# A change to a kernel

A Trainium2 kernel in raw Bass. Each change is traced through the code before it is run; then its result is given, and at the end why.

## The kernel

This version passes the check below. Parts that the changes do not touch are left out, as marked.

~~~python
import functools
from contextlib import ExitStack
import concourse.bass as bass
from concourse import mybir
F32 = mybir.dt.float32
U32 = mybir.dt.uint32
ALU = mybir.AluOpType
ACT = mybir.ActivationFunctionType
AX = mybir.AxisListType
B, T, C = 4, 512, 256
H, HS = 4, 64
L = 32
TILES = T // L
CH = 2
SLABS = TILES // CH
BLK = CH * B
NT = BLK * L
UN = CH * H
GR = 2 * H
SL = CH * L
E, HID, G = 8, 512, 16
# ... lines 22 to 41 stand in the diff
def turns():
    steps = [(step[:step.index(":")], int(step[step.index(":") + 1:])) for step in ORDER]
    least, most = min(ahead for _, ahead in steps), max(ahead for _, ahead in steps)
    for turn in range(-most, SLABS - least):
# ... lines 46 to 52 stand in the diff
            return ctx.enter_context(nc.semaphore(name))
        at = [0]
        WORDS = 52000
        arena = ctx.enter_context(nc.sbuf_tensor("arena", [128, WORDS], F32))
        def carve(*dims):
            n = 1
            for d in dims:
                n *= d
            flat = arena[:, at[0]:at[0] + n]
            at[0] += n
            assert at[0] <= WORDS, at[0]
            if len(dims) == 1:
                return flat
# ... lines 66 to 72 stand in the diff
            cst[name] = carve(width)
        all_consts = arena[:, consts_at:at[0]]
        mixed_by = {name: cst["mixes"][:, 2 * k:2 * k + 2] for k, name in enumerate(MIXES)}
        head_of = {name: cst["headed"][:, 2 * k:2 * k + 2] for k, name in enumerate(HEADED)}
        less_k_a, less_mean, vmean, less_least, lifted_least = carve(2), carve(CH), carve(UN), carve(1), carve(1)
# ... lines 78 to 86 stand in the diff
        ident = cst["ident"]
        shared = at[0]
# ... lines 89 to 92 left out
        xn = carve(CH, C)
        xT = carve(2, CH + 1, B * L)
        xx = carve(2, NT).rearrange("p a (b t) -> p a b t", b=BLK)
# ... lines 96 to 98 left out
        invp, kP, bP = (carve(GR * SL) for _ in range(3))
        prod = [carve(2, B, SL + 1) for _ in range(2)]
        ar = [carve(2, CH, B, 2 * L) for _ in range(2)]
        state = carve(B, 2, HS)
        v, v2nd, vgate, sig_w, gate, rtv = (carve(CH, C) for _ in range(6))
        vsum, rt = carve(UN), carve(UN)
        vc, gw, qg = ([carve(CH, C) for _ in range(2)] for _ in range(3))
# ... lines 106 to 109 left out
        w_s, sa = carve(C), carve(C)
        ysq, yn, z = carve(CH, C), carve(CH, C), carve(CH, C)
# ... lines 112 to 156 stand in the diff
            if n > 0:
                engine.wait_ge(s[name], n if most is None else min(n, most))
# ... lines 159 to 168 left out
        def flat(x):
            return x.rearrange("p a b -> p (a b)")
# ... lines 171 to 173 left out
        def _(sp):
            sp.dma_start(bias_rows, tok_bias[:, :]).then_inc(s["bias_in"], 16)
            sp.dma_start(all_consts, consts[:, :]).then_inc(s["consts_in"], 16)
            sp.dma_start(w_sb["k"], W[1]).then_inc(s["wk_in"], 16)
            sp.dma_start(w_sb["r"], W[0]).then_inc(s["wr_in"], 16)
            sp.dma_start(w_sb["v"], W[2]).then_inc(s["weights_in"], 16)
            for dst, src in ((v1_sb, v1), (w1_sb, w1), (a1_sb, a1), (g1_sb, g1)):
                sp.dma_start(dst, src[:, :, :]).then_inc(s["weights_in"], 16)
            for dst, src, rows in ((w2_sb, w2, 65), (a2_sb, a2, 128), (v2_sb, v2, 33), (g2_sb, g2, 128)):
# ... lines 183 to 227 stand in the diff
            pool.dma_start(ids, tokens[:, :]).then_inc(s["ids_in"], 16)
            pool.wait_ge(s["ids_in"], 16)
            for t in range(TILES):
                pool.indirect_dma_start(out=res[:, t, :], out_offset=None, in_=table[:, :],
                                        in_offset=bass.IndirectOffsetOnAxis(ap=ids[:, t:t + 1], axis=0)
# ... lines 233 to 235 left out
            def emit(step, i):
                n, par = i + 1, i % 2
                if step == "F.stats":
                    pool.wait_ge(s["biased"], n)
                    rows = res[:, i * CH:(i + 1) * CH, :]
# ... lines 241 to 255 left out
                elif step == "P.q":
# ... lines 257 to 261 left out
                    pool.wait_ge(s["g_ok"], n)
                    P.tensor_tensor(qg[par], rtv, gate, ALU.mult)
                elif step == "O.yn":
                    pool.wait_ge(s["yn_ok"], n)
                    P.tensor_tensor(yn, yn, gw[par], ALU.mult).then_inc(s["yg_ok"], 1)
                    pool.wait_ge(s["yg_ok"], n)
# ... lines 268 to 285 stand in the diff
            A.preload_act_table_set("natural_log_exp_and_others")
            act.wait_ge(s["zeroed"], 2)
            act.wait_ge(s["consts_in"], 16)
            def emit(step, i):
# ... lines 290 to 382 left out
                elif step == "Q.A1":
                    act.wait_ge(s["sa_ps"], 2 * i + 2)
                    A.copy(sa, ps[:, 4, C:2 * C]).then_inc(s["sa_ok"], 1)
                elif step == "O.sq":
                    act.wait_ge(s["y_ps"], 2 * i + 2)
                    A.activation(flat(ysq), ps[:, 5, :], ACT.Square).then_inc(s["ysq_ok"], 1)
                elif step == "O.red":
                    act.wait_ge(s["yvar_ok"], n)
# ... lines 391 to 413 stand in the diff
                if q >= 2:
                    act.wait_ge(s["h_ps"], q - 1)
                nc.scalar.copy(x_sT[b], ps[:, b, 0:256].rearrange("p (a t) -> p a t", a=2)).then_inc(s["xsT_ok"], 1)
            def gelu_h(q):
                act.wait_ge(s["pre_ok"], q + 1)
                nc.scalar.activation(hT[q % 2], h_pre[q % 2], ACT.Gelu).then_inc(s["act_ok"], 1)
# ... lines 420 to 422 left out
            for q in range(SORTED):
                if q + 2 < SORTED:
                    copy_x(q + 2)
                if q + 1 < SORTED:
                    gelu_h(q + 1)
        @block.vector
# ... lines 429 to 434 stand in the diff
            V.memset(less_least, -KEY_LEAST)
            V.memset(lifted_least, KEY_LEAST * 2 ** LIFT)
# ... lines 437 to 456 left out
            def emit(step, i):
# ... lines 458 to 572 left out
                elif step == "O.red":
                    dve.wait_ge(s["ysq_ok"], n)
                    V.reduce_sum(yvar, per_unit(ysq), axis=AX.X).then_inc(s["yvar_ok"], 1)
                elif step == "O.yn":
                    dve.wait_ge(s["yrs_ok"], n)
                    V.scalar_tensor_tensor(out=per_unit(yn), in0=ps[:, 5, :].rearrange("p (u x) -> p u x", u=UN), scalar=1.0,
                                           in1=yrs.unsqueeze(2).broadcast_to([128, UN, HS]), op0=ALU.mult, op1=ALU.mult).then_inc(s["yn_ok"], 1)
                elif step == "O.add":
                    dve.wait_ge(s["res_ok"], n)
# ... lines 582 to 647 stand in the diff
            V.tensor_tensor_scan(end_e, ones_sb[:, 0:E], tiles_e, 0.0, ALU.mult, ALU.add).then_inc(s["route"], 1)
            dve.wait_ge(s["route"], routed("end"))
            V.tensor_tensor(base_e, end_e, tiles_e, ALU.subtract).then_inc(s["route"], 1)
            V.tensor_tensor(passed, end_e.unsqueeze(1).broadcast_to([128, SORTED, E]),
                            cst["tile_no"].unsqueeze(2).broadcast_to([128, SORTED, E]), ALU.is_le).then_inc(s["route"], 1)
            dve.wait_ge(s["route"], routed("base"))
            V.scalar_tensor_tensor(out=start_t, in0=base_e.unsqueeze(2).broadcast_to([128, E, TILES]), scalar=128.0, in1=start_t,
                                   op0=ALU.mult, op1=ALU.add).then_inc(s["route"], 1)
            dve.wait_ge(s["route"], routed("start2"))
            V.tensor_tensor(place_e, ps[:, 4, 0:128].rearrange("p (t e) -> p t e", e=E), start_t.rearrange("p e t -> p t e"),
                            ALU.add).then_inc(s["route"], 1)
            dve.wait_ge(s["route"], routed("place"))
            V.tensor_tensor(place_e, place_e, onehot, ALU.mult).then_inc(s["route"], 1)
# ... lines 661 to 668 stand in the diff
            dve.wait_ge(s["route"], routed("owner2"))
# ... lines 670 to 687 stand in the diff
                V.tensor_tensor(h_pre[b], ps[:, 2 + b, :].rearrange("p (m t) -> p m t", m=HC),
# ... lines 689 to 707 stand in the diff
            pe.wait_ge(s["zeroed"], 1)
            mul = functools.partial(nc.tensor.matmul, skip_group_check=True)
            tri_1 = cst["tri"].rearrange("p (b x) -> p b x", b=B)[:, :, 0:L]
            r_k_of = cst["r_k_of"]
            def headed(w, src, bank):
# ... lines 713 to 730 left out
            def emit(step, i):
# ... lines 732 to 746 left out
                elif step == "P.r":
# ... lines 748 to 751 left out
                    headed(w_sb["r"], mix[1], 2).then_inc(s["r_ps"], 1)
                elif step == "P.v":
                    if i == 0:
                        pe.wait_ge(s["weights_in"], 16 * 10)
                    pe.wait_ge(s["mix_ok"], 6 * i + 3)
                    by_token(w_sb["v"], mix[2], 3).then_inc(s["v_ps"], 1)
                elif step == "P.lv":
                    for kt in range(2):
                        last = mul(ps[0:32, 0, 0:NT], v1_sb[:, kt, :], mix[2][:, kt, :], start=kt == 0, stop=kt == 1)
                    last.then_inc(s["lv_ps"], 1)
                elif step == "P.lwa":
# ... lines 763 to 1018 left out
                elif step == "O.zT":
                    pe.wait_ge(s["z_ok"], n)
                    for p in range(2):
# ... lines 1022 to 1027 stand in the diff
                    by_token(w_sb["o"], zT, 7).then_inc(s["o_ps"], 1)
# ... lines 1029 to 1084 stand in the diff
                pe.wait_ge(s[f"w1_in{q % WB}"], 16 * (q // WB + 1))
                pe.wait_ge(s["xsT_ok"], q + 1)
                if q >= 2:
                    pe.wait_ge(s["pre_ok"], q - 1)
# ... lines 1089 to 1092 left out
                last.then_inc(s["h_ps"], 1)
            def down_h(q):
                b = q % 2
# ... lines 1096 to 1102 stand in the diff
            pe.wait_ge(s["owner_u"], 1)
            up_x(0)
# ... lines 1105 to 1112 left out
def kernel(**inputs):
# ... lines 1114 to 1117 left out
    P = "L0_attn_"
    def two(w):
        return np.ascontiguousarray(w.reshape(2, 128, -1).transpose(1, 0, 2))
    row = np.arange(128)
# ... lines 1122 to 1130 left out
    made = {
# ... lines 1132 to 1134 left out
        "pairs": strict * (t[:, None] // 2 == col[None, :] // 2).astype(f),
        "eye": (t[:, None] == col[None, :]).astype(f),
        "low": np.concatenate(low, axis=1),
# ... lines 1138 to 1143 stand in the diff
        "r_k_of": np.concatenate([np.block([[heads[2 * h2][:, None], none], [none, heads[2 * h2 + 1][:, None]]]) for h2 in range(2)], axis=1),
        "ln_rows": np.broadcast_to(np.concatenate([a[P + "ln_w"], a[P + "ln_b"]]), (128, 2 * C)),
    }
    arrays = {
        "table": np.ascontiguousarray(a["L0_tok_weight"].T),
        "tokens": np.ascontiguousarray(a["x"].reshape(B, TILES, L).transpose(0, 2, 1).reshape(128, TILES)).view(np.uint32),
        "tok_bias": np.ascontiguousarray(np.broadcast_to(a["L0_tok_bias"], (128, C))),
        "consts": np.ascontiguousarray(np.concatenate([made[name] for name, _ in CONSTS], axis=1)),
        "W": np.stack([two(a[P + "W" + c]) for c in "rkvo"]),
# ... lines 1153 to 1170 stand in the diff
~~~

## The check

Each version is built for the chip and then run in the instruction-level simulator with its race detector on. The run must end, and the outputs must be finite and agree with the reference within bounds. A version can fail by a data race, a semaphore race, a deadlock, NaN or inf, wrong values, a read of memory that it has not written, or a refusal by the build. The simulator fills memory that was never written with NaN and refuses most reads of bytes that still belong to an earlier tile.

## Change 1, to the kernel above

~~~diff
--- before.py
+++ after.py
@@ -22,20 +22,21 @@
 HC = HID // 128
 FT = 4
 FN = FT * 128
-WB = 3
-ROUTE = """wgsq wgsum wgmax wginv lg2 topi topf count scan_t more start tiles end base passed start2 place place2 place3 owner owner2 esum score""".split()
+WB, XB = 3, 4
+ROUTE = """scan_t more start tiles end base passed start2 place place2 place3 place_int slot_int slot base_no of_tile owner owner2 esum score""".split()
 SORTED = TILES + E - 1
 DECAY = -0.6065306597126334
 LIFT, LN2 = 20, 0.6931471805599453
 LN_EPS, GN_EPS, KEY_LEAST = 1e-5, 0.00064, 1e-24
-ORDER = """Q.X0:0 F.xn:2 P.norm:1 O.red:-1 Q.T0:0 P.v:1 Q.X1:0 P.lv:1 Q.T1:0 P.lwa:1 F.xT:2 O.yn:-1 Q.X2:0 P.vga:1 F.xx:2 Q.T2:0
-P.key:1 P.wup:1 Q.W0:0 O.zT:-1 P.lg:1 Q.X3:0 P.cum:1 P.vc:1 P.decay:1 Q.T3:0 P.rt:1 Q.A0:0 P.kP:1 P.ar:1 P.tokk:1
-P.bP:1 Q.S0:0 P.k:2 P.M:1 F.stats:3 F.rstd:3 P.q:1 O.out:-1 Q.W1:0 P.g:1 O.add:-1 Q.A1:0 P.tokb:1 P.masks:1 Q.S1:0
-O.sq:0 P.r:2""".split()
+ORDER = """Q.X0:0 F.xn:2 N.st:-2 P.norm:1 O.red:-1 N.rs:-2 R.T0:0 Q.T0:0 N.lm:-2 P.v:1 N.xn:-2 R.L0:0 Q.X1:0 P.lv:1 R.T1:0 Q.T1:0 P.lwa:1 R.L1:0
+F.xT:2 O.yn:-1 Q.X2:0 P.vga:1 R.T2:0 F.xx:2 Q.T2:0 R.L2:0 P.key:1 P.wup:1 Q.W0:0 O.zT:-1 P.lg:1 Q.X3:0 R.T3:0 P.cum:1 P.vc:1 P.decay:1 Q.T3:0
+P.rt:1 R.L3:0 Q.A0:0 P.kP:1 P.ar:1 P.tokk:1 P.bP:1 Q.S0:0 R.T4:0 P.k:2 P.M:1 F.stats:3 F.rstd:3 P.q:1 O.out:-1 R.L4:0 Q.W1:0 P.g:1 O.add:-1
+R.T5:0 Q.A1:0 P.tokb:1 P.masks:1 Q.S1:0 R.L5:0 O.sq:0 P.r:2 R.T6:-1 R.L6:-1 R.T7:-2 R.L7:-2 E.norm:0 E.turn:0 E.fold:0""".split()
+EARLY = 2
 MIXES = ["x_k", "x_r", "x_v", "x_w", "x_a", "x_g"]
 HEADED = ["k_k", "k_a", "a0"]
 CONSTS = [("ident", 128), ("ones_bd", 128), ("tri", B * SL), ("within", 2 * L), ("pairs", L), ("eye", L), ("low", 4 * L), ("iota", E),
-          ("before", 128), ("tile_rows", TILES), ("tile_no", SORTED), ("mixes", 2 * len(MIXES)), ("headed", 2 * len(HEADED)), ("r_k_of", H),
+          ("before", 128), ("tile_rows", TILES), ("tile_no", SORTED), ("slots", 128), ("row_no", TILES), ("mixes", 2 * len(MIXES)), ("headed", 2 * len(HEADED)), ("r_k_of", H),
           ("ln_rows", 2 * C)]
 def routed(step):
     return ROUTE.index(step) + 1
@@ -46,7 +47,7 @@
         for step, ahead in steps:
             if 0 <= turn + ahead < SLABS:
                 yield step, turn + ahead
-def build(nc, table, tokens, tok_bias, consts, W, w1, w2, a1, a2, v1, v2, g1, g2, w_red, wg, W1, W2, b2, sorted_x, sorted_o, out):
+def build(nc, table, tokens, tok_bias, consts, W, w1, w2, a1, a2, v1, v2, g1, g2, w_red, wg, W1, W2, b2, kept, out):
     ctx = ExitStack()
     with ctx:
         def sem(name):
@@ -66,7 +67,7 @@
             names = "abcdef"[:len(dims)]
             return flat.rearrange(f"p ({' '.join(names)}) -> p {' '.join(names)}",
                                   **{k: d for k, d in zip(names[:-1], dims[:-1])})
-        res = carve(TILES, C)
+        res = xn2 = carve(TILES, C)
         cst = {}
         consts_at = at[0]
         for name, width in CONSTS:
@@ -78,9 +79,9 @@
         ln_w, ln_b = cst["ln_rows"][:, 0:C], cst["ln_rows"][:, C:2 * C]
         stats = carve(CH, 6)
         stats2 = carve(TILES, 6)
-        moments = carve(TILES, 2)
-        stdev = carve(TILES)
-        rstd = carve(TILES)
+        moments, moments2 = carve(CH, 2), carve(TILES, 2)
+        stdev, rstd = carve(CH), carve(CH)
+        stdev2, rstd2, less_mean2 = carve(TILES), carve(TILES), carve(TILES)
         eps_ln, eps_gn, lift = carve(1), carve(1), carve(1)
         ids = carve(TILES).bitcast(U32)
         zero_row = carve(C)
@@ -112,45 +113,43 @@
         yvar, yrs = carve(UN), carve(UN)
         zT = carve(2, NT)
         attn_end = at[0]
+        xT2 = [carve(2, CH * 128) for _ in range(2)]
+        W2_sb = carve(E * HC * C)
+        b2_sb = carve(E * C)
+        wred_sb, wl = carve(2 * 128), carve(2, E)
+        wg_sb, wgn, wgsq, wgT, wgs = carve(G), carve(G), carve(G), carve(E), carve(3)
+        logits, ex, onehot = carve(TILES, E), carve(TILES, E), carve(TILES, E)
+        ones_sb, keep_e = carve(128), carve(E * TILES)
+        top, topf = carve(TILES, E), carve(TILES)
+        topi = carve(TILES, E).bitcast(U32)
         at[0] = shared
-        xn2 = carve(TILES, C)
-        xT2 = carve(2, TILES * 128)
-        red = carve(TILES * 128)
-        logits, ex, onehot, picked = carve(TILES, E), carve(TILES, E), carve(TILES, E), carve(TILES, E)
-        top, topf = carve(TILES, E), carve(TILES, E)
-        topi = carve(TILES, E).bitcast(U32)
         esum, score = carve(TILES), carve(TILES)
-        pickedT = carve(TILES * 128)
-        wred_sb = carve(2, G)
-        wg_sb, wgn, wgsq, wgT = carve(G), carve(G), carve(G), carve(E)
-        wgs = carve(2)
-        b2_sb = carve(C)
-        W1_s = [carve(2 * HID + HC) for _ in range(WB)]
-        W2_sb = carve(E * HC * C)
-        ones_sb = carve(128)
-        keep_e = carve(E * TILES)
-        count, upto_t, start_t = carve(E, TILES), carve(E, TILES), carve(E, TILES)
+        upto_t, start_t = carve(E, TILES), carve(E, TILES)
         more, tiles_e, end_e, base_e = carve(E, TILES), carve(E), carve(E), carve(E)
-        place_e, place_f = carve(TILES, E), carve(TILES)
-        place = carve(TILES).bitcast(U32)
+        place_e, place_f, slot_f, first_f = carve(TILES, E), carve(TILES), carve(TILES), carve(TILES)
+        place_u, slot_u = carve(TILES).bitcast(U32), carve(TILES).bitcast(U32)
         passed, owner_f = carve(SORTED, E), carve(SORTED)
         owner = carve(SORTED).bitcast(U32)
-        x_s = [carve(C) for _ in range(2)]
+        at_slot = carve(TILES, 128)
+        of_tile, wanted = carve(TILES, SORTED), carve(TILES, 2, SORTED)
+        rows_u, row_score = carve(SORTED).bitcast(U32), carve(SORTED)
+        W1_s = [carve(2 * HID + HC) for _ in range(WB)]
+        x_s = [carve(2, C) for _ in range(XB)]
         x_sT = [carve(2, 128) for _ in range(2)]
         h_pre = [carve(HC, 128) for _ in range(2)]
         hT = [carve(HC, 128) for _ in range(2)]
-        o_s = [carve(C) for _ in range(2)]
-        back = carve(TILES, C)
+        o_b, o_s = ([carve(C) for _ in range(2)] for _ in range(2))
         ps = ctx.enter_context(nc.psum_tensor("ps", [128, 8, 512], F32))
         names = """route consts_in bias_in wk_in wr_in weights_in ids_in rows_in0 rows_in1 rows_in zeroed m_half w_half s_half biased res_ok stats1_ok
         mom1_ok sd1_ok rstd1_ok lessm_ok xn_ok xT_ps xT_carry xT_ok xx_ok mix_ok k_ps kk_ok sq_ok r_ps v_ps v_ok lv_ps lv_ok
         vd_ok lwa_ps la_ok vga_ps a_ok t1_ok vg_ok vs_ok v2_ok wup_ps sig_ok lg_ps g_ps g_ok cum_ps invp_ok nrm_ps nmax_ok
         lnk_ok key_ok rk_ok ar_ok rt_ps rt_ok kP_ok bP_ok tokk_ps tokk_ok tokb_ps tokb_ok vsum_ok vmean_ok vc_ok rtv_ok
         rtvb_ok m_ps nb_ok t0_ok u_ok x_ps x_ok t_ps t_ok w_ps w_ok sa_ps sa_ok s_ps y_ps s_ok0 s_sum s_ok1 ysq_ok yvar_ok
-        lny_ok yrs_ok yn_ok yg_ok z_ok zT_ps zT_ok o_ps slab_ok ffn_in stats2_ok mom2_ok sd2_ok rstd2_ok xn2_ok xT2_ps xT2_ok
-        red_ps red_ok wgsd_ok wgn_ok wgT_ps wgT_ok lg2_ps topv_ok onehot_ok dif_ok exp_ok picked_ok pT_ps pT_ok b2_ps b2_ok
-        zero_ok cleared ffn_set wexp_in tot_ps place_u owner_u scattered xs_in0 xs_in1 xsT_ps xsT_ok h_ps pre_ok act_ok w1_in0 w1_in1 w1_in2
-        o2_ps o2_ok o_out0 o_out1 back_in0 back_in1 back_in2 back_in3 final_ok out_done""".split()
+        lny_ok yrs_ok yn_ok yg_ok z_ok zT_ps zT_ok o_ps slab_ok zero_ok ffn_in b2_in w2_in stats2_ok mom2_ok sd2_ok rstd2_ok
+        lessm2_ok xn2_ok wgsq_ok wgsum_ok wgmax_ok wgln_ok wginv_ok wgn_ok wgT_ps wgT_ok wl_ps wl_ok xT2_ps xT2_ok lg2_ps
+        logits_ok topv_ok topi_ok topf_ok onehot_ok dif_ok exp_ok ffn_set trash_in res_kept xn2_kept tot_ps wanted_ok slot_ok lists_ps
+        lists_ok owner_u w1_in0 w1_in1 w1_in2 xs_in0 xs_in1 xs_in2 xs_in3 xsT_ps xsT_ok h_ps pre_ok act_ok o2_ps ob_ok o2_ok
+        o_out0 o_out1""".split()
         s = {n: sem(n) for n in names}
         block = ctx.enter_context(nc.Block())
         def after(engine, name, n, most=None):
@@ -183,45 +182,29 @@
                 sp.dma_start(dst[0:rows, :], src[:, :]).then_inc(s["weights_in"], 16)
             sp.dma_start(w_sb["o"], W[3]).then_inc(s["weights_in"], 16)
             sp.wait_ge(s["zero_ok"], 1)
-            sp.dma_start(sorted_x.rearrange("(q p) c -> p q c", p=128),
-                         zero_row.unsqueeze(1).broadcast_to([128, SORTED, C])).then_inc(s["cleared"], 16)
-            sp.wait_ge(s["slab_ok"], SLABS)
-            sp.dma_start(wred_sb, w_red[:, :, :]).then_inc(s["ffn_in"], 16)
+            sp.dma_start(kept[0:1, :].rearrange("r (w x) -> r w x", w=2), zero_row[0:1, :].unsqueeze(1).broadcast_to([1, 2, C])).then_inc(s["trash_in"], 16)
+            sp.dma_start(wred_sb[0:G, :], w_red[:, :]).then_inc(s["ffn_in"], 16)
             sp.dma_start(wg_sb[0:E, :], wg[:, :]).then_inc(s["ffn_in"], 16)
-            sp.dma_start(b2_sb[0:E, :], b2[:, :]).then_inc(s["ffn_in"], 16)
+            def keep(i):
+                of = kept[1 + i * CH * 128:1 + (i + 1) * CH * 128, :].rearrange("(c p) (w x) -> p c w x", p=128, w=2)
+                sp.wait_ge(s["slab_ok"], i + 1)
+                sp.dma_start(of[:, :, 1, :], res[:, i * CH:(i + 1) * CH, :]).then_inc(s["res_kept"], 16)
+                sp.wait_ge(s["xn2_ok"], i + 1)
+                sp.dma_start(of[:, :, 0, :], xn2[:, i * CH:(i + 1) * CH, :]).then_inc(s["xn2_kept"], 16)
+            keep(0)
             for e in range(E):
-                sp.dma_start(W2_sb[:, e * HC * C:(e + 1) * HC * C], W2[e]).then_inc(s["wexp_in"], 16)
+                sp.dma_start(W2_sb[:, e * HC * C:(e + 1) * HC * C], W2[e]).then_inc(s["w2_in"], 16)
+            sp.dma_start(b2_sb, b2[:, :]).then_inc(s["b2_in"], 16)
+            for i in range(1, SLABS):
+                keep(i)
             def load_w(q):
                 if q >= WB:
                     sp.wait_ge(s["pre_ok"], q - WB + 1)
                 e = sp.value_load(owner[0:1, q:q + 1], min_val=0, max_val=E - 1)
                 sp.dma_start(W1_s[q % WB], W1[bass.ds(e, 1)].rearrange("e p x -> (e p) x")).then_inc(s[f"w1_in{q % WB}"], 16)
-            def load_x(q):
-                if q >= 2:
-                    sp.wait_ge(s["xsT_ps"], q - 1)
-                sp.dma_start(x_s[q % 2], sorted_x[q * 128:(q + 1) * 128, :]).then_inc(s[f"xs_in{q % 2}"], 16)
             sp.wait_ge(s["owner_u"], 1)
-            for q in range(WB):
+            for q in range(SORTED):
                 load_w(q)
-            sp.wait_ge(s["scattered"], 16 * TILES)
-            load_x(0)
-            load_x(1)
-            load_x(2)
-            load_x(3)
-            for q in range(SORTED):
-                if q + 1 + WB < SORTED and q:
-                    load_w(q + 1 + WB)
-                elif not q:
-                    load_w(WB)
-                    load_w(WB + 1)
-                if q + 4 < SORTED:
-                    load_x(q + 4)
-                sp.wait_ge(s["o2_ok"], q + 1)
-                sp.dma_start(sorted_o[q * 128:(q + 1) * 128, :], o_s[q % 2]).then_inc(s[f"o_out{q % 2}"], 16)
-            for t in range(TILES):
-                sp.wait_ge(s["final_ok"], t + 1)
-                sp.dma_start(out[t], res[:, t, :]).then_inc(s["out_done"], 16)
-            sp.wait_ge(s["out_done"], 16 * TILES)
         @block.gpsimd
         def _(pool):
             P = nc.gpsimd
@@ -268,18 +251,23 @@
                     P.tensor_tensor(z, yn, qg[par], ALU.add).then_inc(s["z_ok"], 1)
             for step, i in turns():
                 emit(step, i)
-            pool.wait_ge(s["cleared"], 16)
-            pool.wait_ge(s["place_u"], 1)
-            pool.wait_ge(s["xn2_ok"], TILES)
-            for t in range(TILES):
-                pool.indirect_dma_start(out=sorted_x[:, :], out_offset=bass.IndirectOffsetOnAxis(ap=place[:, t:t + 1], axis=0),
-                                        in_=xn2[:, t, :], in_offset=None).then_inc(s["scattered"], 16)
+            def fetch(q):
+                pool.indirect_dma_start(out=x_s[q % XB].rearrange("p w x -> p (w x)"), out_offset=None, in_=kept[:, :],
+                                        in_offset=bass.IndirectOffsetOnAxis(ap=rows_u[:, q:q + 1], axis=0)
+                                        ).then_inc(s[f"xs_in{q % XB}"], 16)
+            pool.wait_ge(s["trash_in"], 16)
+            pool.wait_ge(s["xn2_kept"], 16 * SLABS)
+            pool.wait_ge(s["lists_ok"], 1)
+            for q in range(XB):
+                fetch(q)
+            for q in range(SORTED):
+                pool.wait_ge(s["o2_ok"], q + 1)
+                if q + XB < SORTED:
+                    fetch(q + XB)
+                pool.indirect_dma_start(out=out[:, :], out_offset=bass.IndirectOffsetOnAxis(ap=rows_u[:, q:q + 1], axis=0),
+                                        in_=o_s[q % 2], in_offset=None).then_inc(s[f"o_out{q % 2}"], 16)
             for b in range(2):
                 pool.wait_ge(s[f"o_out{b}"], 16 * ((SORTED + 1 - b) // 2))
-            for t in range(TILES):
-                pool.indirect_dma_start(out=back[:, t, :], out_offset=None, in_=sorted_o[:, :],
-                                        in_offset=bass.IndirectOffsetOnAxis(ap=place[:, t:t + 1], axis=0)
-                                        ).then_inc(s[f"back_in{t // FT}"], 16)
         @block.scalar
         def _(act):
             A = nc.scalar
@@ -391,23 +379,42 @@
                     A.activation(yrs, yvar, ACT.Ln, scale=1.0 / HS, bias=eps_gn).then_inc(s["lny_ok"], 1)
                     act.wait_ge(s["lny_ok"], n)
                     A.activation(yrs, yrs, ACT.Exp, scale=-0.5).then_inc(s["yrs_ok"], 1)
+                elif step == "N.rs":
+                    rows = slice(i * CH, (i + 1) * CH)
+                    act.wait_ge(s["mom2_ok"], n)
+                    A.activation(stdev2[:, rows], moments2[:, rows, 1], ACT.Ln, bias=eps_ln).then_inc(s["sd2_ok"], 1)
+                    act.wait_ge(s["sd2_ok"], n)
+                    A.activation(rstd2[:, rows], stdev2[:, rows], ACT.Exp, scale=-0.5).then_inc(s["rstd2_ok"], 1)
+                elif step == "N.xn":
+                    act.wait_ge(s["lessm2_ok"], n)
+                    act.wait_ge(s["res_kept"], 16 * n)
+                    for t in range(i * CH, (i + 1) * CH):
+                        last = A.activation(xn2[:, t, :], res[:, t, :], ACT.Identity, scale=rstd2[:, t:t + 1], bias=less_mean2[:, t:t + 1])
+                    last.then_inc(s["xn2_ok"], 1)
+                elif step[:3] == "R.T" and i == SLABS - 1:
+                    j = int(step[3:])
+                    act.wait_ge(s["xT2_ps"], j + 1)
+                    after(act, "lg2_ps", j - 1)
+                    A.copy(flat(xT2[j % 2]), ps[:, j % 2, :]).then_inc(s["xT2_ok"], 1)
+                elif step == "E.norm" and i == EARLY:
+                    act.wait_ge(s["wgmax_ok"], 1)
+                    A.activation(wgs[0:E, 1:2], wgs[0:E, 1:2], ACT.Ln).then_inc(s["wgln_ok"], 1)
+                    act.wait_ge(s["wgln_ok"], 1)
+                    A.activation(wgs[0:E, 2:3], wgs[0:E, 1:2], ACT.Exp, scale=-0.5).then_inc(s["wginv_ok"], 1)
+                elif step == "E.turn" and i == EARLY:
+                    act.wait_ge(s["wgT_ps"], 1)
+                    A.copy(wgT[0:G, :], ps[0:G, 6, C:C + E]).then_inc(s["wgT_ok"], 1)
+                elif step == "E.fold" and i == EARLY:
+                    act.wait_ge(s["wl_ps"], 1)
+                    A.copy(flat(wl), ps[:, 6, C + 16:C + 16 + 2 * E]).then_inc(s["wl_ok"], 1)
                 elif step == "O.zT":
                     act.wait_ge(s["zT_ps"], n)
                     A.copy(flat(zT), ps[:, 7, :]).then_inc(s["zT_ok"], 1)
             for step, i in turns():
                 emit(step, i)
-            act.wait_ge(s["mom2_ok"], 1)
-            nc.scalar.activation(stdev, moments[:, :, 1], ACT.Sqrt, bias=eps_ln).then_inc(s["sd2_ok"], 1)
-            act.wait_ge(s["route"], routed("wgsum"))
-            nc.scalar.activation(wgs[0:E, 1:2], wgs[0:E, 0:1], ACT.Sqrt).then_inc(s["wgsd_ok"], 1)
-            for t in range(0, TILES, FT):
-                act.wait_ge(s["xT2_ps"], t // FT + 1)
-                nc.scalar.copy(xT2[:, :, t * 128:(t + FT) * 128], ps[:, 2 * (t // FT % 2):2 * (t // FT % 2) + 2, :]).then_inc(s["xT2_ok"], 1)
-            for t in range(TILES // FT):
-                act.wait_ge(s["red_ps"], t + 1)
-                nc.scalar.copy(red[0:G, t * FN:(t + 1) * FN], ps[0:G, 6 + t % 2, :]).then_inc(s["red_ok"], 1)
             act.wait_ge(s["dif_ok"], 1)
-            nc.scalar.activation(ex, ex, ACT.Exp).then_inc(s["exp_ok"], 1)
+            A.activation(ex, ex, ACT.Exp).then_inc(s["exp_ok"], 1)
+            A.preload_act_table_set("gelu_and_others")
             def copy_x(q):
                 b = q % 2
                 act.wait_ge(s["xsT_ps"], q + 1)
@@ -429,6 +436,10 @@
         def _(dve):
             V = nc.vector
             V.memset(zero_row, 0.0).then_inc(s["zero_ok"], 1)
+            V.memset(ones_sb, 1.0)
+            V.memset(keep_e, 1.0).then_inc(s["ffn_set"], 1)
+            dve.wait_ge(s["ffn_set"], 1)
+            V.memset(keep_e.rearrange("p (e t) -> p e t", t=TILES)[:, :, 0:1], 0.0).then_inc(s["ffn_set"], 1)
             V.memset(eps_ln, LN_EPS)
             V.memset(eps_gn, GN_EPS)
             V.memset(lift, 0.5 * LIFT * LN2)
@@ -582,66 +593,59 @@
                     dve.wait_ge(s["o_ps"], n)
                     rows = res[:, i * CH:(i + 1) * CH, :].rearrange("p t c -> p (t c)")
                     V.tensor_tensor(rows, ps[:, 7, :], rows, ALU.add).then_inc(s["slab_ok"], 1)
-                    if i:
-                        dve.wait_ge(s["slab_ok"], i)
-                        for tile in range((i - 1) * CH, i * CH):
-                            V.bn_stats(stats2[:, tile, :], res[:, tile, :]).then_inc(s["stats2_ok"], 1)
+                elif step == "N.st":
+                    dve.wait_ge(s["slab_ok"], n)
+                    for t in range(i * CH, (i + 1) * CH):
+                        last = V.bn_stats(stats2[:, t, :], res[:, t, :])
+                    last.then_inc(s["stats2_ok"], 1)
+                    dve.wait_ge(s["stats2_ok"], n)
+                    for t in range(i * CH, (i + 1) * CH):
+                        last = V.bn_aggr(moments2[:, t, :], stats2[:, t, :])
+                    last.then_inc(s["mom2_ok"], 1)
+                elif step == "N.lm":
+                    rows = slice(i * CH, (i + 1) * CH)
+                    dve.wait_ge(s["rstd2_ok"], n)
+                    V.scalar_tensor_tensor(out=less_mean2[:, rows], in0=moments2[:, rows, 0], scalar=-1.0, in1=rstd2[:, rows], op0=ALU.mult,
+                                           op1=ALU.mult).then_inc(s["lessm2_ok"], 1)
+                elif step[:3] == "R.L" and i == SLABS - 1:
+                    j = int(step[3:])
+                    ours = range(j * CH, (j + 1) * CH)
+                    rows = slice(j * CH, (j + 1) * CH)
+                    dve.wait_ge(s["lg2_ps"], j + 1)
+                    V.tensor_copy(logits[:, rows, :], ps[:, 6, C + j * CH * E:C + (j + 1) * CH * E].rearrange("p (t e) -> p t e", e=E)).then_inc(s["logits_ok"], 1)
+                    dve.wait_ge(s["logits_ok"], j + 1)
+                    for t in ours:
+                        last = V.max(top[:, t, :], logits[:, t, :])
+                    last.then_inc(s["topv_ok"], 1)
+                    dve.wait_ge(s["topv_ok"], j + 1)
+                    for t in ours:
+                        last = V.max_index(topi[:, t, :], top[:, t, :], logits[:, t, :])
+                    last.then_inc(s["topi_ok"], 1)
+                    dve.wait_ge(s["topi_ok"], j + 1)
+                    V.tensor_copy(topf[:, rows], topi[:, rows, 0]).then_inc(s["topf_ok"], 1)
+                    dve.wait_ge(s["topf_ok"], j + 1)
+                    V.tensor_tensor(onehot[:, rows, :], cst["iota"].unsqueeze(1).broadcast_to([128, CH, E]),
+                                    topf[:, rows].unsqueeze(2).broadcast_to([128, CH, E]), ALU.is_equal).then_inc(s["onehot_ok"], 1)
+                elif step == "E.norm" and i == EARLY:
+                    dve.wait_ge(s["ffn_in"], 32)
+                    V.tensor_tensor(wgsq[0:E, :], wg_sb[0:E, :], wg_sb[0:E, :], ALU.mult).then_inc(s["wgsq_ok"], 1)
+                    dve.wait_ge(s["wgsq_ok"], 1)
+                    V.reduce_sum(wgs[0:E, 0:1], wgsq[0:E, :], axis=AX.X).then_inc(s["wgsum_ok"], 1)
+                    dve.wait_ge(s["wgsum_ok"], 1)
+                    V.tensor_scalar(wgs[0:E, 1:2], wgs[0:E, 0:1], 1e-8, None, ALU.max).then_inc(s["wgmax_ok"], 1)
+                elif step == "E.turn" and i == EARLY:
+                    dve.wait_ge(s["wginv_ok"], 1)
+                    V.tensor_scalar(wgn[0:E, :], wg_sb[0:E, :], wgs[0:E, 2:3], None, ALU.mult).then_inc(s["wgn_ok"], 1)
             for step, i in turns():
                 emit(step, i)
-            dve.wait_ge(s["slab_ok"], SLABS)
-            V.memset(ones_sb, 1.0)
-            V.memset(keep_e, 1.0).then_inc(s["ffn_set"], 1)
-            dve.wait_ge(s["ffn_set"], 1)
-            V.memset(keep_e.rearrange("p (e t) -> p e t", t=TILES)[:, :, 0:1], 0.0).then_inc(s["ffn_set"], 1)
-            for t in range(TILES - CH, TILES):
-                V.bn_stats(stats2[:, t, :], res[:, t, :]).then_inc(s["stats2_ok"], 1)
-            for t in range(TILES):
-                dve.wait_ge(s["stats2_ok"], t + 1)
-                last = V.bn_aggr(moments[:, t, :], stats2[:, t, :])
-            last.then_inc(s["mom2_ok"], 1)
-            dve.wait_ge(s["ffn_in"], 48)
-            V.tensor_tensor(wgsq[0:E, :], wg_sb[0:E, :], wg_sb[0:E, :], ALU.mult).then_inc(s["route"], 1)
-            dve.wait_ge(s["route"], routed("wgsq"))
-            V.reduce_sum(wgs[0:E, 0:1], wgsq[0:E, :], axis=AX.X).then_inc(s["route"], 1)
-            dve.wait_ge(s["sd2_ok"], 1)
-            V.reciprocal(rstd, stdev).then_inc(s["rstd2_ok"], 1)
-            dve.wait_ge(s["rstd2_ok"], 1)
-            for t in range(TILES):
-                V.tensor_scalar(xn2[:, t, :], res[:, t, :], moments[:, t, 0:1], rstd[:, t:t + 1],
-                                ALU.subtract, ALU.mult).then_inc(s["xn2_ok"], 1)
-            dve.wait_ge(s["wgsd_ok"], 1)
-            V.tensor_scalar(wgs[0:E, 1:2], wgs[0:E, 1:2], 1e-4, None, ALU.max).then_inc(s["route"], 1)
-            dve.wait_ge(s["route"], routed("wgmax"))
-            V.reciprocal(wgs[0:E, 0:1], wgs[0:E, 1:2]).then_inc(s["route"], 1)
-            dve.wait_ge(s["route"], routed("wginv"))
-            V.tensor_scalar(wgn[0:E, :], wg_sb[0:E, :], wgs[0:E, 0:1], None, ALU.mult).then_inc(s["wgn_ok"], 1)
-            dve.wait_ge(s["wgT_ps"], 1)
-            V.tensor_copy(wgT[0:G, :], ps[0:G, 4, 0:E]).then_inc(s["wgT_ok"], 1)
-            dve.wait_ge(s["lg2_ps"], 1)
-            V.tensor_copy(logits, ps[:, 5, 0:TILES * E].rearrange("p (t e) -> p t e", e=E)).then_inc(s["route"], 1)
-            dve.wait_ge(s["route"], routed("lg2"))
-            for t in range(TILES):
-                V.max(top[:, t, :], logits[:, t, :]).then_inc(s["topv_ok"], 1)
-            for t in range(TILES):
-                dve.wait_ge(s["topv_ok"], t + 1)
-                last = V.max_index(topi[:, t, :], top[:, t, :], logits[:, t, :])
-            last.then_inc(s["route"], 1)
             V.tensor_tensor(ex, logits, top[:, :, 0:1].broadcast_to([128, TILES, E]), ALU.subtract).then_inc(s["dif_ok"], 1)
-            dve.wait_ge(s["route"], routed("topi"))
-            V.tensor_copy(topf[:, :, 0:1], topi[:, :, 0:1]).then_inc(s["route"], 1)
-            dve.wait_ge(s["route"], routed("topf"))
-            V.tensor_tensor(onehot, cst["iota"].unsqueeze(1).broadcast_to([128, TILES, E]),
-                            topf[:, :, 0:1].broadcast_to([128, TILES, E]), ALU.is_equal).then_inc(s["onehot_ok"], 1)
             dve.wait_ge(s["ffn_set"], 2)
             dve.wait_ge(s["tot_ps"], 1)
-            V.tensor_copy(count, ps[:, 4, 128:256].rearrange("p (t e) -> p e t", e=E)).then_inc(s["route"], 1)
-            dve.wait_ge(s["route"], routed("count"))
-            V.tensor_tensor_scan(upto_t.rearrange("p e t -> p (e t)"), keep_e, count.rearrange("p e t -> p (e t)"), 0.0,
-                                 ALU.mult, ALU.add).then_inc(s["route"], 1)
+            V.tensor_tensor_scan(upto_t.rearrange("p e t -> p (e t)"), keep_e, ps[:, 4, 128:256], 0.0, ALU.mult, ALU.add).then_inc(s["route"], 1)
             dve.wait_ge(s["route"], routed("scan_t"))
             V.tensor_tensor(more, cst["tile_rows"].unsqueeze(1).broadcast_to([128, E, TILES]),
                             upto_t[:, :, TILES - 1:TILES].broadcast_to([128, E, TILES]), ALU.is_lt).then_inc(s["route"], 1)
-            V.tensor_tensor(start_t, upto_t, count, ALU.subtract).then_inc(s["route"], 1)
+            V.tensor_tensor(start_t, upto_t, ps[:, 4, 128:256].rearrange("p (e t) -> p e t", e=E), ALU.subtract).then_inc(s["route"], 1)
             dve.wait_ge(s["route"], routed("more"))
             V.reduce_sum(tiles_e, more, axis=AX.X).then_inc(s["route"], 1)
             dve.wait_ge(s["route"], routed("tiles"))
@@ -661,8 +665,16 @@
             dve.wait_ge(s["route"], routed("place2"))
             V.reduce_sum(place_f, place_e, axis=AX.X).then_inc(s["route"], 1)
             dve.wait_ge(s["route"], routed("place3"))
-            V.tensor_copy(place, place_f).then_inc(s["place_u"], 1)
-            dve.wait_ge(s["route"], routed("passed"))
+            V.tensor_copy(place_u, place_f).then_inc(s["route"], 1)
+            dve.wait_ge(s["route"], routed("place_int"))
+            V.tensor_scalar(slot_u, place_u, 127, None, ALU.bitwise_and).then_inc(s["route"], 1)
+            dve.wait_ge(s["route"], routed("slot_int"))
+            V.tensor_copy(slot_f, slot_u).then_inc(s["route"], 1)
+            dve.wait_ge(s["route"], routed("slot"))
+            V.tensor_tensor(first_f, place_f, slot_f, ALU.subtract).then_inc(s["route"], 1)
+            dve.wait_ge(s["route"], routed("base_no"))
+            V.scalar_tensor_tensor(out=of_tile, in0=cst["tile_no"].unsqueeze(1).broadcast_to([128, TILES, SORTED]), scalar=128.0,
+                                   in1=first_f.unsqueeze(2).broadcast_to([128, TILES, SORTED]), op0=ALU.mult, op1=ALU.is_equal).then_inc(s["route"], 1)
             V.reduce_sum(owner_f, passed, axis=AX.X).then_inc(s["route"], 1)
             dve.wait_ge(s["route"], routed("owner"))
             V.tensor_scalar(owner_f, owner_f, float(E - 1), None, ALU.min).then_inc(s["route"], 1)
@@ -670,18 +682,17 @@
             V.tensor_copy(owner, owner_f).then_inc(s["owner_u"], 1)
             dve.wait_ge(s["exp_ok"], 1)
             V.reduce_sum(esum, ex, axis=AX.X).then_inc(s["route"], 1)
+            V.tensor_tensor(wanted[:, :, 0, :], of_tile, cst["row_no"].unsqueeze(2).broadcast_to([128, TILES, SORTED]), ALU.mult)
             dve.wait_ge(s["route"], routed("esum"))
             V.reciprocal(score, esum).then_inc(s["route"], 1)
             dve.wait_ge(s["route"], routed("score"))
-            dve.wait_ge(s["onehot_ok"], 1)
-            V.tensor_tensor(picked, onehot, score.unsqueeze(2).broadcast_to([128, TILES, E]), ALU.mult).then_inc(s["picked_ok"], 1)
-            dve.wait_ge(s["picked_ok"], 1)
+            V.tensor_tensor(wanted[:, :, 1, :], of_tile, score.unsqueeze(2).broadcast_to([128, TILES, SORTED]), ALU.mult).then_inc(s["wanted_ok"], 1)
             for t in range(0, TILES, FT):
-                dve.wait_ge(s["pT_ps"], t // FT + 1)
-                V.tensor_copy(pickedT[0:E, t * 128:(t + FT) * 128], ps[0:E, 6, :]).then_inc(s["pT_ok"], 1)
-            for t in range(TILES):
-                dve.wait_ge(s["b2_ps"], t + 1)
-                V.tensor_tensor(res[:, t, :], ps[:, 4 + t % 2, 0:C], res[:, t, :], ALU.add).then_inc(s["b2_ok"], 1)
+                V.tensor_tensor(at_slot[:, t:t + FT, :], cst["slots"].unsqueeze(1).broadcast_to([128, FT, 128]),
+                                slot_f[:, t:t + FT].unsqueeze(2).broadcast_to([128, FT, 128]), ALU.is_equal).then_inc(s["slot_ok"], 1)
+            dve.wait_ge(s["lists_ps"], 1)
+            V.tensor_copy(rows_u, ps[:, 5, 0:SORTED]).then_inc(s["lists_ok"], 1)
+            V.tensor_copy(row_score, ps[:, 5, SORTED:2 * SORTED]).then_inc(s["lists_ok"], 1)
             def pre(q):
                 b = q % 2
                 dve.wait_ge(s["h_ps"], q + 1)
@@ -689,19 +700,21 @@
                                 W1_s[q % WB][:, 2 * HID:2 * HID + HC].unsqueeze(2).broadcast_to([128, HC, 128]), ALU.add).then_inc(s["pre_ok"], 1)
             def result(q):
                 b = q % 2
+                e = dve.value_load(owner[0:1, q:q + 1], min_val=0, max_val=E - 1)
                 dve.wait_ge(s["o2_ps"], q + 1)
+                V.tensor_tensor(o_b[b], ps[:, 6 + b, 0:C], b2_sb[:, bass.ds(e * C, C)], ALU.add).then_inc(s["ob_ok"], 1)
+                dve.wait_ge(s["ob_ok"], q + 1)
                 if q >= 2:
                     dve.wait_ge(s[f"o_out{b}"], 16 * (q // 2))
-                V.tensor_copy(o_s[b], ps[:, 6 + b, 0:C]).then_inc(s["o2_ok"], 1)
+                V.scalar_tensor_tensor(out=o_s[b], in0=o_b[b], scalar=row_score[:, q:q + 1], in1=x_s[q % XB][:, 1, :], op0=ALU.mult,
+                                       op1=ALU.add).then_inc(s["o2_ok"], 1)
+            dve.wait_ge(s["b2_in"], 16)
+            dve.wait_ge(s["lists_ok"], 2)
             pre(0)
             for q in range(SORTED):
                 if q + 1 < SORTED:
                     pre(q + 1)
                 result(q)
-            for t in range(TILES):
-                dve.wait_ge(s[f"back_in{t // FT}"], 16 * FT)
-                V.scalar_tensor_tensor(out=res[:, t, :], in0=back[:, t, :], scalar=score[:, t:t + 1], in1=res[:, t, :],
-                                       op0=ALU.mult, op1=ALU.add).then_inc(s["final_ok"], 1)
         @block.tensor
         def _(pe):
             pe.wait_ge(s["consts_in"], 16)
@@ -1022,6 +1035,34 @@
                         for c in range(CH):
                             last = nc.tensor.transpose(ps[:, 7, p * NT + c * 128:p * NT + (c + 1) * 128], z[:, c, p * 128:(p + 1) * 128], ident)
                     last.then_inc(s["zT_ps"], 1)
+                elif step[:3] == "R.T" and i == SLABS - 1:
+                    j = int(step[3:])
+                    pe.wait_ge(s["xn2_ok"], j + 1)
+                    if j < 2:
+                        pe.wait_ge(s["g_ok" if j == 0 else "tokb_ok"], SLABS)
+                    else:
+                        pe.wait_ge(s["xT2_ok"], j - 1)
+                    for p in range(2):
+                        for c in range(CH):
+                            last = nc.tensor.transpose(ps[:, j % 2, p * NT + c * 128:p * NT + (c + 1) * 128], xn2[:, j * CH + c, p * 128:(p + 1) * 128], ident)
+                    last.then_inc(s["xT2_ps"], 1)
+                elif step[:3] == "R.L" and i == SLABS - 1:
+                    j = int(step[3:])
+                    pe.wait_ge(s["xT2_ok"], j + 1)
+                    pe.wait_ge(s["wl_ok"], 1)
+                    for c in range(CH):
+                        t = j * CH + c
+                        for p in range(2):
+                            last = mul(ps[:, 6, C + t * E:C + (t + 1) * E], xT2[j % 2][:, p, c * 128:(c + 1) * 128], wl[:, p, :], start=p == 0, stop=p == 1)
+                    last.then_inc(s["lg2_ps"], 1)
+                elif step == "E.turn" and i == EARLY:
+                    pe.wait_ge(s["wgn_ok"], 1)
+                    nc.tensor.transpose(ps[0:G, 6, C:C + E], wgn[0:E, :], ident[0:E, 0:E]).then_inc(s["wgT_ps"], 1)
+                elif step == "E.fold" and i == EARLY:
+                    pe.wait_ge(s["wgT_ok"], 1)
+                    for p in range(2):
+                        last = mul(ps[:, 6, C + 16 + p * E:C + 16 + (p + 1) * E], wred_sb[0:G, p * 128:(p + 1) * 128], wgT[0:G, :], start=True, stop=True)
+                    last.then_inc(s["wl_ps"], 1)
                 elif step == "O.out":
                     after(pe, "s_ok0", i + 2, 1 * SLABS)
                     pe.wait_ge(s["zT_ok"], n)
@@ -1029,56 +1070,23 @@
             for step, i in turns():
                 emit(step, i)
             mm = nc.tensor.matmul
-            pe.wait_ge(s["slab_ok"], SLABS)
-            for t in range(0, TILES, FT):
-                pe.wait_ge(s["xn2_ok"], t + FT)
-                if t >= 2 * FT:
-                    pe.wait_ge(s["xT2_ok"], t // FT - 1)
-                for p in range(2):
-                    for c in range(FT):
-                        last = nc.tensor.transpose(ps[:, 2 * (t // FT % 2) + p, c * 128:(c + 1) * 128], xn2[:, t + c, p * 128:(p + 1) * 128], ident)
-                last.then_inc(s["xT2_ps"], 1)
-            pe.wait_ge(s["ffn_in"], 48)
-            for t in range(TILES // FT):
-                pe.wait_ge(s["xT2_ok"], t + 1)
-                if t >= 2:
-                    pe.wait_ge(s["red_ok"], t - 1)
-                for p in range(2):
-                    last = mm(ps[0:G, 6 + t % 2, :], wred_sb[:, p, :], xT2[:, p, t * FN:(t + 1) * FN], start=p == 0, stop=p == 1)
-                last.then_inc(s["red_ps"], 1)
-            pe.wait_ge(s["wgn_ok"], 1)
-            nc.tensor.transpose(ps[0:G, 4, 0:E], wgn[0:E, :], ident[0:E, 0:E]).then_inc(s["wgT_ps"], 1)
-            pe.wait_ge(s["wgT_ok"], 1)
-            pe.wait_ge(s["red_ok"], TILES // FT)
+            pe.wait_ge(s["onehot_ok"], SLABS)
+            mm(ps[:, 4, 0:128], cst["before"], onehot.rearrange("p t e -> p (t e)"), start=True, stop=True)
+            mm(ps[:, 4, 128:256], ones_sb, onehot.rearrange("p t e -> p e t"), start=True, stop=True).then_inc(s["tot_ps"], 1)
+            pe.wait_ge(s["wanted_ok"], 1)
             for t in range(TILES):
-                last = mm(ps[:, 5, t * E:(t + 1) * E], red[0:G, t * 128:(t + 1) * 128], wgT[0:G, :], start=True, stop=True)
-            last.then_inc(s["lg2_ps"], 1)
-            pe.wait_ge(s["onehot_ok"], 1)
-            pe.wait_ge(s["wgT_ok"], 1)
-            mm(ps[:, 4, 0:128], cst["before"], onehot.rearrange("p t e -> p (t e)"), start=True, stop=True)
-            mm(ps[:, 4, 128:256], ones_sb, onehot.rearrange("p t e -> p (t e)"), start=True, stop=True).then_inc(s["tot_ps"], 1)
-            pe.wait_ge(s["route"], routed("place"))
-            pe.wait_ge(s["picked_ok"], 1)
-            for t in range(0, TILES, FT):
-                if t:
-                    pe.wait_ge(s["pT_ok"], t // FT)
-                for c in range(FT):
-                    last = nc.tensor.transpose(ps[0:E, 6, c * 128:(c + 1) * 128], picked[:, t + c, :], ident)
-                last.then_inc(s["pT_ps"], 1)
-            for t in range(TILES):
-                pe.wait_ge(s["pT_ok"], t // FT + 1)
-                if t >= 2:
-                    pe.wait_ge(s["b2_ok"], t - 1)
-                mm(ps[:, 4 + t % 2, 0:C], pickedT[0:E, t * 128:(t + 1) * 128], b2_sb[0:E, :], start=True, stop=True).then_inc(s["b2_ps"], 1)
-            pe.wait_ge(s["b2_ok"], TILES)
-            pe.wait_ge(s["wexp_in"], 16 * E)
+                if t % FT == 0:
+                    pe.wait_ge(s["slot_ok"], t // FT + 1)
+                last = mm(ps[:, 5, 0:2 * SORTED], at_slot[:, t, :], flat(wanted[:, t]), start=t == 0, stop=t == TILES - 1)
+            last.then_inc(s["lists_ps"], 1)
+            pe.wait_ge(s["w2_in"], 16 * E)
             def up_x(q):
                 b = q % 2
-                pe.wait_ge(s[f"xs_in{b}"], 16 * (q // 2 + 1))
+                pe.wait_ge(s[f"xs_in{q % XB}"], 16 * (q // XB + 1))
                 if q >= 2:
                     pe.wait_ge(s["xsT_ok"], q - 1)
                 for p in range(2):
-                    last = nc.tensor.transpose(ps[:, b, p * 128:(p + 1) * 128], x_s[b][:, p * 128:(p + 1) * 128], ident)
+                    last = nc.tensor.transpose(ps[:, b, p * 128:(p + 1) * 128], x_s[q % XB][:, 0, p * 128:(p + 1) * 128], ident)
                 last.then_inc(s["xsT_ps"], 1)
             def up_h(q):
                 b = q % 2
@@ -1096,7 +1104,7 @@
                 e = pe.value_load(owner[0:1, q:q + 1], min_val=0, max_val=E - 1)
                 pe.wait_ge(s["act_ok"], q + 1)
                 if q >= 2:
-                    pe.wait_ge(s["o2_ok"], q - 1)
+                    pe.wait_ge(s["ob_ok"], q - 1)
                 for m in range(HC):
                     last = mm(ps[:, 6 + b, 0:C], hT[b][:, m, :], W2_sb[:, bass.ds(e * (HC * C) + m * C, C)], start=m == 0, stop=m == HC - 1)
                 last.then_inc(s["o2_ps"], 1)
@@ -1138,6 +1146,8 @@
         "before": (row[:, None] < row[None, :]).astype(f),
         "tile_rows": np.broadcast_to(128 * np.arange(TILES, dtype=f), (128, TILES)),
         "tile_no": np.broadcast_to(np.arange(SORTED, dtype=f), (128, SORTED)),
+        "slots": np.broadcast_to(np.arange(128, dtype=f), (128, 128)),
+        "row_no": (1 + row[:, None] + 128 * np.arange(TILES)[None, :]).astype(f),
         "iota": np.broadcast_to(np.arange(E, dtype=f), (128, E)),
         "mixes": np.concatenate([a[P + v].reshape(2, 128).T for v in MIXES], axis=1),
         "headed": np.concatenate([a[P + v].reshape(2, 128).T for v in HEADED], axis=1),
@@ -1153,18 +1163,18 @@
         "w1": two(a[P + "w1"]), "w2": np.concatenate([a[P + "w2"], a[P + "w0"].reshape(1, C)], axis=0),
         "a1": two(a[P + "a1"]), "a2": np.concatenate([a[P + "a2"]] * 2, axis=0),
         "v1": two(a[P + "v1"]), "v2": np.concatenate([a[P + "v2"], a[P + "v0"].reshape(1, C)], axis=0), "g1": two(a[P + "g1"]), "g2": a[P + "g2"],
-        "w_red": two(a["L0_ffn_w_red"]), "wg": a["L0_ffn_wg"],
+        "w_red": a["L0_ffn_w_red"].T, "wg": a["L0_ffn_wg"],
         "W1": np.concatenate([a["L0_ffn_W1"].reshape(E, 2, 128, HID).transpose(0, 2, 1, 3).reshape(E, 128, 2 * HID),
                               a["L0_ffn_b1"].reshape(E, HC, 128).transpose(0, 2, 1)], axis=2),
         "W2": np.ascontiguousarray(a["L0_ffn_W2"].reshape(E, HC, 128, C).transpose(0, 2, 1, 3)),
-        "b2": a["L0_ffn_b2"],
+        "b2": np.broadcast_to(a["L0_ffn_b2"].reshape(1, E * C), (128, E * C)),
     }
     arrays = {name: np.ascontiguousarray(value) for name, value in arrays.items()}
     nc = bacc.Bacc("TRN2", target_bir_lowering=False, num_devices=1)
     args = [nc.dram_tensor(name, value.shape, mybir.dt.from_np(value.dtype), kind="ExternalInput").ap()
             for name, value in arrays.items()]
-    args += [nc.dram_tensor(name, (SORTED * 128, C), F32, kind="Internal").ap() for name in ("sorted_x", "sorted_o")]
-    args.append(nc.dram_tensor("out", (TILES, 128, C), F32, kind="ExternalOutput").ap())
+    args.append(nc.dram_tensor("kept", (TILES * 128 + 1, 2 * C), F32, kind="Internal").ap())
+    args.append(nc.dram_tensor("out", (TILES * 128 + 1, C), F32, kind="ExternalOutput").ap())
     build(nc, *args)
     got = run_bass_kernel_spmd(nc, [arrays], core_ids=[0]).results[0]["out"]
-    return np.ascontiguousarray(np.asarray(got).reshape(TILES, B, L, C).transpose(1, 0, 2, 3).reshape(B, T, C))
+    return np.ascontiguousarray(np.asarray(got)[1:].reshape(TILES, B, L, C).transpose(1, 0, 2, 3).reshape(B, T, C))
~~~

### Trace

1. Hunks in diff order.
   - Constants: XB=4, a new ROUTE list, ORDER with N.*, R.* and E.* steps, and the constants "slots" and "row_no".
   - Carving: `res = xn2`; router buffers placed past `attn_end`; FFN buffers restart at `shared`; semaphores renamed.
   - SP: DRAM `kept` takes res and xn2 per slab, `load_w` loops alone, and the load_x and output DMAs go.
   - Pool: row gathers from `kept`, row scatters to `out`.
   - ACT, DVE, PE: norm and router work move into the turns (banks 0, 1 and the upper half of 6); row lists are built in bank 5; `result` adds bias, score and residual.
   - Host: w_red transposed, b2 broadcast, out has 2049 rows.

2. Turns. Offsets run from -2 to 3, so turns run -3..9. N.* of slab i falls in turn i+2. R.T0 to R.L5 fall in turn 7, R.T6/R.L6 in turn 8 and R.T7/R.L7 in turn 9. N.xn of slabs 5, 6 and 7 falls in turns 7, 8 and 9, each before its R.T. No engine is asked for a slab ahead of its producer.

3. In-place norm. Could ACT overwrite res before it is saved? N.xn waits `res_kept` at 16*n, and SP issues that DMA after `slab_ok` reaches i+1. SP's next res DMA comes only after `xn2_ok`, so two res DMAs never share the count in flight. ACT's rstd2 reaches its own later read through `rstd2_ok`, DVE, then `lessm2_ok`. The chain is closed on both sides.

4. SP order. ffn_in and trash_in are issued before keep(0), so E.norm in turn 2 does not depend on slab progress. The W2 loads do not block keep(1). No cycle appears.

5. E steps. wgsq, sum, max, Ln, Exp, wgn, transpose, wgT, fold, wl: each hop has its own semaphore. wred_sb[0:16] is [16,256]; each fold gives [128,8] at bank 6 columns 272 and 280. The second `start=True` clears only written-bits, not data. Logits land at 256..383 and overwrite wgT and wl, but `wl_ok` precedes R.L. Attention's own use of bank 6 is in lines left out.

6. R steps. R.T j writes bank j%2; for j≥2 it waits `xT2_ok` j-1, so copy j-2 is finished. The first uses wait g_ok and tokb_ok at 8; which attention values hold banks 0 and 1 is partly left out. ACT's `after(act, "lg2_ps", j - 1)` frees xT2[j%2]. DVE copies logits j from bank 6 while PE may write j+1 there: columns are disjoint (16 each), yet nothing orders the two accesses by bank. The Trainium skill's PSUM page states that a PE write and a VectorE read of one bank and quadrant collide on silicon. By bytes there is no overlap. This stays a risk, dependent on whether the pair is checked by bank.

7. Route counts. scan 1, more 2, start 3, tiles 4, end 5, base 6, passed 7, start2 8, place 9, place2 10, place3 11, place_int 12, slot_int 13, slot 14, base_no 15, of_tile 16, owner 17, owner2 18, esum 19, score 20. These match the increments in code order. `upto_t` is ordered (e t); PE now writes totals as "p e t", and keep_e zeroes each t=0, so the scan agrees. Each DVE operation has one PSUM tensor input at most. The moving operand [128,8,16] against a flat 128-column output has equal element counts; how the builder treats the differing ranks is not shown.

8. Lists. For place 300: slot 44, first 256, tile 2. The matmul over 16 tiles sums one-hot slot times row number (at most 2048) and score, giving [128,46] in bank 5. Empty slots give row 0 and score 0. `wanted[:, :, 0, :]` has no increment, but the score instruction that DVE waits for comes after it, before the instruction raising wanted_ok.

9. Memory. The shared block adds to about 12.8k words: W1_s 3084, at_slot 2048, x_s 2048, h_pre and hT 2048, o_b and o_s 1024, wanted 736, and others. The printed attention carves alone exceed 18k, so the block ends below attn_end, short of W2_sb. Its writers start after onehot_ok 8, hence after slab_ok 8. The total against 52000 cannot be formed from the printed lines; about 15k words follow attn_end.

10. Expert loop. fetch(q+4) follows o2_ok q+1, when x_s[q%4] has been read. PE waits 16*(q//4+1): q=0 16, q=4 32, q=22 96. o_s[b] waits 16*(q//2). ob_ok q-1 frees bank 6+b. hT and h_pre are ordered because pre(q) follows result(q-2) on DVE. DVE's owner load follows the list chain, past owner's completion. SP's W1_s reuse waits pre_ok q-2.

11. `kept` reads: Pool waits trash_in and xn2_kept 128; res_kept is implied through xn2_ok. Row t*128+p+1 matches row_no.

12. Scatters. Padded slots all write out row 0, and scatters q and q+1 can be in flight together, with o_out awaited only two later. The Trainium skill's DMA page says DMAs on one queue are not ordered. Row 0 is dropped by `[1:]`, so values are safe. Could the detector object? The passing version also left several scatters into the whole `sorted_x` in flight, though with distinct rows, so a whole-tensor treatment would already have objected. Row-exact treatment could still report row 0.

13. Weighing. Values, counts and waits agree throughout. No certain fault is found. The riskiest new access for values is the in-place xn2, closed by `act.wait_ge(s["res_kept"], 16 * n)`. Residual risks are row 0 of out, bank 6 sharing and unprinted bank use, all of them races. The forecast is a pass.

Verdict before the run: it passes the check (chance of passing: 66 in 100).

### Result

The version failed with a data race.

~~~text
PsumBankConflict: PSUM bank conflict (core 0): PE WRITE(ps) and the earlier Activation READ(ps) both use PSUM bank 6, partitions 0-31, and nothing orders them: the earlier instruction is Activation instruction #170 and engine PE is only synchronized with Activation instructions through #169.
Prior Instruction I-1182 : ACT TensorCopy wait:S[wl_ps]>=1 out=[dt.float32@arena_set+49834:[[52000, 128], [1, 16]]] in=[dt.float32@ps_set+3344:[[4096, 128], [1, 16]]]  update:S[wl_ok]++1
Current Instruction I-5423 :  PE Matmult wait:S[x_ok]>=13 out=[dt.float32@ps_set+3072:[[4096, 32], [1, 32]]] in=[dt.float32@arena_set+34970:[[52000, 32], [1, 32]], dt.float32@arena_set+35482:[[52000, 32], [1, 32]]] start_tensor_calc=True stop_tensor_calc=True tile_size=(32, 32) tile_position=(0, 0) 
~~~

## Trying a fix

The message sets ACT's `wl` copy, 16 columns of bank 6 from 272 (offset 3344), against PE's `Matmult` at column 0 of that bank (offset 3072), which waits `x_ok` >= 13. It is likely `Q.T0` of slab 3. `E.fold` runs in turn 2, and PE waits `wl_ok` only in `R.L0`, turn 7. The line that ends `E.fold` on PE leaves the read open, so PE must wait `wl_ok` there. The logits repeat the slip: `R.L` writes bank 6 among slab 7's `Q` steps, and DVE's `logits` copy is ordered against no following PE write; earlier attention readers are likely open too. Bank `j % 2` is free after `xT2_ok` j+1 until `R.T` j+2, so logits placed there need only `logits_ok` before that step and no left-out wait.

~~~diff
--- before.py
+++ after.py
@@ -613,5 +613,5 @@
                     rows = slice(j * CH, (j + 1) * CH)
                     dve.wait_ge(s["lg2_ps"], j + 1)
-                    V.tensor_copy(logits[:, rows, :], ps[:, 6, C + j * CH * E:C + (j + 1) * CH * E].rearrange("p (t e) -> p t e", e=E)).then_inc(s["logits_ok"], 1)
+                    V.tensor_copy(logits[:, rows, :], ps[:, j % 2, 0:CH * E].rearrange("p (t e) -> p t e", e=E)).then_inc(s["logits_ok"], 1)
                     dve.wait_ge(s["logits_ok"], j + 1)
                     for t in ours:
@@ -1042,5 +1042,5 @@
                         pe.wait_ge(s["g_ok" if j == 0 else "tokb_ok"], SLABS)
                     else:
-                        pe.wait_ge(s["xT2_ok"], j - 1)
+                        pe.wait_ge(s["logits_ok"], j - 1)
                     for p in range(2):
                         for c in range(CH):
@@ -1052,7 +1052,6 @@
                     pe.wait_ge(s["wl_ok"], 1)
                     for c in range(CH):
-                        t = j * CH + c
                         for p in range(2):
-                            last = mul(ps[:, 6, C + t * E:C + (t + 1) * E], xT2[j % 2][:, p, c * 128:(c + 1) * 128], wl[:, p, :], start=p == 0, stop=p == 1)
+                            last = mul(ps[:, j % 2, c * E:(c + 1) * E], xT2[j % 2][:, p, c * 128:(c + 1) * 128], wl[:, p, :], start=p == 0, stop=p == 1)
                     last.then_inc(s["lg2_ps"], 1)
                 elif step == "E.turn" and i == EARLY:
@@ -1064,4 +1063,5 @@
                         last = mul(ps[:, 6, C + 16 + p * E:C + 16 + (p + 1) * E], wred_sb[0:G, p * 128:(p + 1) * 128], wgT[0:G, :], start=True, stop=True)
                     last.then_inc(s["wl_ps"], 1)
+                    pe.wait_ge(s["wl_ok"], 1)
                 elif step == "O.out":
                     after(pe, "s_ok0", i + 2, 1 * SLABS)
~~~

PE cannot pass `E.fold` before `wl` is read, and ACT's copy needs only `wl_ps`, so no cycle forms. `R.T` j waits `logits_ok` j-1, raised by DVE in `R.L` j-2, earlier in `ORDER`; that also implies the old `xT2_ok` wait. Logits leave bank 6. The remaining risk is that left-out attention steps use banks 0 or 1 in turn 7, or that a later fault, such as the scatters to row 0, was hidden. Chance of passing: 69 in 100.

The patched version failed with a data race.

~~~text
RaceCondition: Single-core race (core 0)
WRITE(out) without proper synchronization with prior op WRITE(out) that updates o_out0 to 16, but this WRITE only waited on o_out0 >= 0. Both are SDMA packets (numbered per (queue, engine) ring, over the whole run, in the order their producers registered them): prior is packets on SWDGE queue 0 (qPoolDynamic) engines 8,9,10,11,12,13,14,15 (#22 on engine 0); current is packets on SWDGE queue 0 (qPoolDynamic) engines 12,13,14,15 (#24 on engine 0): the two DMAs spray these bytes over their engines differently (or the simulator does not know which engine moves which byte of one of them, as for a D [cut]
[cut]
~~~

### A second try, on top of the first

The bank 6 report is gone, and the run now reaches the expert loop: the first fault no longer shows, and the risk that step 12 named does. The prior write to `out` raises `o_out0` to 16, so it is scatter 0. The current one holds `o_out0` >= 0 only; it is likely scatter 1, since scatter 2 follows `o2_ok` 3, before which DVE waits `o_out0` at 16. Padded slots carry row 0 in `rows_u`, so two scatters write it, over engines 8 to 15 and 12 to 15. Nothing orders them across engines, and `[1:]` on the host does not end the race. The rest of the message is cut. Scatter q must follow completion of scatter q-1: `o_out` of parity (q-1) % 2 at 16 * ((q + 1) // 2), waited on Pool just before the scatter.

~~~diff
--- before.py
+++ after.py
@@ -265,4 +265,6 @@
                 if q + XB < SORTED:
                     fetch(q + XB)
+                if q:
+                    pool.wait_ge(s[f"o_out{(q - 1) % 2}"], 16 * ((q + 1) // 2))
                 pool.indirect_dma_start(out=out[:, :], out_offset=bass.IndirectOffsetOnAxis(ap=rows_u[:, q:q + 1], axis=0),
                                         in_=o_s[q % 2], in_offset=None).then_inc(s[f"o_out{q % 2}"], 16)
~~~

Scatters 1, 2 and 3 wait for `o_out0` 16, `o_out1` 16 and `o_out0` 32, exactly the increments already issued, so neither a deadlock nor an early pass follows. The next increment of each semaphore comes after the wait. All writes to `out` from different scatters become ordered. Repeated rows inside one scatter remain, but scatter 0 was not reported alone. A later fault in the loop or wrong values could still show. Chance of passing: 84 in 100.

The patched version passed the check.

The run confirms both patches together under the check; no chip ran it. Neither the `wl_ok` wait nor the logits move was tested alone. The new wait orders the scatters' distinct rows too, beyond the shared row 0, and gives up the overlap of two scatters. "only in `R.L0`" is false: each `R.L` waits `wl_ok`. "against no following PE write" is too broad: `R.T6` waits `xn2_ok` 7, which follows DVE's logits copies up to 5, and `R.T7` waits `xn2_ok` 8, which follows copy 6, so PE's writes from `R.L6` on were ordered. That bank `j % 2` is free rests on left-out lines. Repeats of row 0 inside one scatter remain; distinct spare rows would end them.

## Why change 1 failed

The deciding rule is in the message and on the Trainium skill's PSUM page, which measured TensorE writes against ScalarE reads at disjoint columns of one bank and quadrant as collisions, with an error and mostly wrong reads. A chip would be harmed whenever the two overlap in time (not run). Before the change the router's PE work came after all attention turns, behind `pe.wait_ge(s["slab_ok"], SLABS)`.

The second fault has its own rule: writes of two DMAs to the same bytes are ordered by waiting for the first one's completion; one queue does not order them. Before the change `place` sent each token to its own row of `sorted_x`, so scatters in flight together shared no bytes. Row lists with empty slots brought in the shared row 0. Since the host drops that row, a chip's kept output would not depend on which write lands last.

The trace in hindsight. Step 5 failed: "`wl_ok` precedes R.L" closed the column overwrite only. It set attention's bank 6 work aside as "in lines left out", though starting at column C hints that the lower half was in use, and no printed PE wait on `wl_ok` stands between turns 2 and 7.

Step 6 did name a second pair of the same class and quoted the rule, then left it as a risk. Its "nothing orders the two accesses by bank" is too broad: for j = 5 and 6, PE's R.T of j+1 waits for `xn2_ok`, which follows DVE's N.lm of slab j+1, and that comes after the logits copy j. For j below 5 other than j = 3 no printed wait orders the pair, so it was a strong reason to forecast a failure; whether left-out attention steps order it cannot be read here, and the run stopped at the first report. The patched version uses bank `j % 2`, with a wait for `logits_ok` at j-1 in R.T.

Step 12 named the second fault and its row-exact reading was the right one. Step 13 kept it as a residual risk and still forecast a pass; a dropped row makes the values safe, but the check reports the race all the same.

Step 9 miscounts. The printed attention carves total 15,664 words, not over 18k, and those after `attn_end` 12,507, not 15k. Its conclusion still holds, as 12,792 is below 15,664.

To carry over. When side work is put into a PSUM bank that a running pipeline also uses, check that each engine's next access to that bank and quadrant waits for the other engine's last one. Disjoint columns do not separate them. Under this check a dump row that several DMAs write needs an order too, or a row for each writer, even when its contents are thrown away.
